# A change to a kernel

A Trainium2 kernel in raw Bass. Each change is traced through the code before it is run; then its result is given, and at the end why.

## The inputs

From the reference program:

~~~python
kernel_name = 'mk_gnn_preln_d2_gnn_r8_310ea3'
~~~

The reference program's inputs, by name, type and shape:

~~~text
x: float32 [6250, 64]
src: int32 [206250]
dst: int32 [206250]
L0_gnn_W1: float32 [64, 128]
L0_gnn_b1: float32 [128]
L0_gnn_W2: float32 [128, 128]
L0_gnn_b2: float32 [128]
L0_gnn_W3: float32 [128, 128]
L0_gnn_b3: float32 [128]
L0_gnn_W4: float32 [128, 64]
L0_gnn_b4: float32 [64]
L1_gnn_WM1: float32 [64, 128]
L1_gnn_bM1: float32 [128]
L1_gnn_WM2: float32 [128, 128]
L1_gnn_bM2: float32 [128]
L1_gnn_WM3: float32 [128, 64]
L1_gnn_bM3: float32 [64]
L1_gnn_WU1: float32 [128, 128]
L1_gnn_bU1: float32 [128]
L1_gnn_WU2: float32 [128, 128]
L1_gnn_bU2: float32 [128]
L1_gnn_WU3: float32 [128, 64]
L1_gnn_bU3: float32 [64]
~~~

## The kernel

This version passes the check below. Parts that the changes do not touch are left out, as marked.

~~~python
import numpy as np
import concourse.bass as bass
from concourse import mybir
from contextlib import ExitStack
FP32 = mybir.dt.float32
BF16 = mybir.dt.bfloat16
I32 = mybir.dt.int32
I16 = mybir.dt.int16
FP32R = mybir.dt.float32r
FP16 = mybir.dt.float16
U16 = mybir.dt.uint16
U8 = mybir.dt.uint8
# ... lines 13 to 16 left out
P = 128
N = 6250
E = 206250
F = 64
H = 128
NW = -(-N // P)
NCH = -(-E // P)
EP = (NCH + 1) * P
NPIV = -(-NCH // P)
FAR = 64 * P
RUN = 64
# ... lines 28 to 34 stand in the diff
GROUP = 32
GROUPS = P // GROUP
HOT_RING = 5
CNT_RING = 3
# ... lines 39 to 43 left out
STEP = 4
SPANS = [(0, 2), (2, 6)] + [(w, min(w + 2 * STEP, NW)) for w in range(6, NW, 2 * STEP)]
PIECE = 7
# ... lines 47 to 53 stand in the diff
    def sb(self, name, shape, dt=FP32):
        return self.ctx.enter_context(self.nc.sbuf_tensor(f"{self.tag}_{name}", shape, dt))
    def ps(self, name, shape, dt=FP32):
        return self.ctx.enter_context(self.nc.psum_tensor(f"{self.tag}_{name}", shape, dt))
    def sem(self, name):
        return self.sems.enter_context(self.nc.semaphore(f"{self.tag}_{name}"))
# ... lines 60 to 64 left out
    return max(g for g, first in enumerate(FIRST_PAIR) if first <= u)
# ... lines 66 to 80 left out
def build(nc, sems, dram, a, xres, sums, keys, seen_sums, ident, load_rest):
    with Phase(nc, "build", sems) as ph:
        sb = ph.sb
# ... lines 84 to 90 stand in the diff
        node = sb("node", [P, NW])
        node_half = sb("node_half", [P, NW])
        grid_lo = sb("grid_lo", [P, P], BF16)
        grid_a = sb("grid_a", [P, NA], BF16)
        ones = sb("ones", [P, P])
# ... lines 96 to 98 left out
        small_b = sb("small_b", [P, P], BF16)
# ... lines 100 to 110 left out
        rows = sb("rows", [P, NW, P], I16)
# ... lines 112 to 127 left out
        ps_out = [ph.ps(f"ps_out{i}", [P, 2, 256]) for i in range(2)]
# ... lines 129 to 167 left out
        with nc.Block() as block:
            @block.sync
            def _(sp):
# ... lines 171 to 179 left out
                for i in range(A_RING):
                    sp.wait_ge(stored[i], 16 * PIECES * len(range(i, NU, A_RING)))
            @block.gpsimd
            def _(pool):
# ... lines 184 to 186 left out
                nc.gpsimd.memset(ones[:, :], 1.0).then_inc(consts, 1)
# ... lines 188 to 190 left out
                nc.gpsimd.iota(grid_lo[:, :], [[1, P]], 0, 0, **kw).then_inc(consts, 1)
                nc.gpsimd.iota(grid_a[:, :], [[1, NA]], 0, 0, **kw).then_inc(consts, 1)
# ... lines 193 to 199 stand in the diff
                                                     bass.IndirectOffsetOnAxis(ap=row_i[:, w:w + 1], axis=0)
                                                     ).then_inc(rows_early if early else rows_in[g], 16)
                def gather_edges(g, lo, hi):
                    pool.wait_ge(starts_known, g + 1)
                    for w in range(lo, hi):
                        nc.gpsimd.indirect_dma_start(edges[:, w, :, :].rearrange("p e k -> p (e k)"), None, a["edges"],
                                                     bass.IndirectOffsetOnAxis(ap=start_i[:, w:w + 1], axis=0)
                                                     ).then_inc(edges_in[g], 16)
# ... lines 208 to 217 stand in the diff
                gather_rows(2, half, SPANS[2][1])
                gather_edges(2, *SPANS[2])
                for t in range(base(NU)):
                    for g in range(2, len(SPANS)):
                        lo, hi = SPANS[g]
# ... lines 223 to 232 left out
            def _(dve):
                v = nc.vector
                done = [0]
                def link(ins):
                    done[0] += 1
                    ins.then_inc(links, 1)
                    dve.wait_ge(links, done[0])
# ... lines 240 to 279 left out
                def match(hot, grid, k, width, u, c, n):
                    shape = [P, n, width // 2, 2]
# ... lines 282 to 350 left out
                for u in range(1, NU):
                    if u > 1:
                        chunk_hots(u, 0, P)
                    for q in range(GROUPS):
# ... lines 355 to 359 left out
                        for g in range(2, len(SPANS)):
                            if (u, q) == (FIRST_PAIR[g] - 1, 0):
                                find_keys(g)
                            if g >= 3 and (u, q) == (FIRST_PAIR[g] - 3, 0):
                                find_starts(g)
# ... lines 365 to 371 stand in the diff
                    act.wait_ge(counted, b + 1)
                    if u >= KEY_RING:
                        act.wait_ge(hot_ready, GROUPS * (u - KEY_RING + 1))
                    nc.scalar.activation(keys_t[:, u % KEY_RING, :, :, :], ps_key[b % CNT_RING][:, :, :, None].broadcast_to([P, 2, P, 2]),
                                         ACT.Identity).then_inc(keys_copied, 1)
                def copy_counts(u, k):
                    b = base(u) + k
                    if k == 0 and u >= A_RING:
                        act.wait_ge(stored[u % A_RING], 16 * PIECES * (u // A_RING))
# ... lines 381 to 442 left out
            def _(pe):
                def turn_keys(u, bank):
                    pe.wait_ge(keyed, group_of(u) + 1)
                    for k in range(2):
                        last = nc.tensor.transpose(ps_key[bank][:, k, :], keys[:, k, 2 * u:2 * u + 2, :].rearrange("p w e -> p (w e)"),
                                                   ident_b[:, :])
                    return last
                def count(u, k):
# ... lines 451 to 458 left out
                    for odd in range(2):
                        kind = (BF16, FP16)[odd]
                        for j, c in enumerate(d[odd::2]):
# ... lines 462 to 464 left out
                            for t in range(both(u)):
                                e = slice(t * RUN, (t + 1) * RUN)
                                last = nc.tensor.matmul(ps_cnt[b % CNT_RING][:, t, j * NW:(j + 1) * NW],
                                                        hot_lo[s % HOT_RING][e, c % GROUP, :].bitcast(kind),
                                                        hot_a[u % 2][e, c, 0:NW].bitcast(kind),
                                                        start=(c == d[0]), stop=(c == d[-1]))
                    last.then_inc(counted, 1)
# ... lines 472 to 478 stand in the diff
                                pe.wait_ge(part2, PIECES)
                                pe.wait_ge(tags, 5)
                            if u >= 2:
# ... lines 482 to 490 stand in the diff
                pe.wait_ge(piv_hot, 1)
                for j in range(NPIV):
                    last = nc.tensor.matmul(ps_hist, piv_lo[:, j, :], piv_hi[:, j, :], start=(j == 0), stop=(j == NPIV - 1))
                last.then_inc(hist_out, 1)
                pe.wait_ge(hist_ready, 1)
                nc.tensor.matmul(ps_row, tri[:, :], hist[:, :], start=True, stop=False)
                nc.tensor.matmul(ps_row, ones[:, :], hist_sum[:, :], start=False, stop=True).then_inc(ranked, 1)
                pe.wait_ge(consts, 9)
                turn_keys(0, 2).then_inc(first_turned, 1)
                def take_off(q, w, parts, last):
# ... lines 501 to 503 left out
                    ins.then_inc(last, 1)
# ... lines 505 to 514 left out
                for q, w in enumerate(sevenths):
# ... lines 516 to 518 left out
                    pe.wait_ge(part1, min(PIECES, q + PIECES - 1))
# ... lines 520 to 529 left out
                use(NU - 1, 0, both(NU - 1) * (NW + 1))
def counts_of(pattern):
    table, seen = [], {}
    for engine in pattern:
# ... lines 534 to 539 stand in the diff
EXPAND = counts_of([("dve", "act")[(e % PIECES) % 2] if e else "pool" for e in range(2 * BLOCKS * PIECES)])
def windows(b):
    return slice(4 * b, min(4 * b + 4, NW))
def columns(b):
    return slice(4 * b * P, min(4 * b + 4, NW) * P)
def net(nc, sems, dram, xres, sums, hT, keys, seen_sums, ident, W, Bc, left, out):
# ... lines 546 to 552 stand in the diff
        xT = sb("xT", [P, 512])
        h1_parts = sb("h1_parts", [P, 512], FP32R)
        wm_high = sb("wm_high", [P, H], I32)
        wm = [sb(f"wm{i}", [P, H], FP32R) for i in range(2)]
        hid = [sb(f"hid{i}", [P, 512]) for i in range(3)]
        high = sb("high", [P, 4, H], I32)
        mid = sb("mid", [P, 4, F])
        h1 = sb("h1", [P, 4, F])
        squares = sb("squares", [P, 4, F])
# ... lines 562 to 567 stand in the diff
        tally = sb("tally", [P, 4, NW])
        totals = sb("totals", [P, 2])
# ... lines 570 to 586 stand in the diff
            ph.sem("norm_" + n) for n in ("sum", "mean", "centre", "square", "sqsum", "root", "inverse", "done"))
        h1_high, h1_split, wm_ready = (ph.sem("p1_" + n) for n in ("h1_high", "h1_split", "wm_ready"))
        turned1, h1_copied, product_m1, relu_m1, product_m2, relu_m2, out_m3, y_ready, y_high, y_split = (
            ph.sem("p1_" + n) for n in ("turned", "h1_copied", "product_m1", "relu_m1", "product_m2", "relu_m2", "out_m3",
                                        "y_ready", "y_high", "y_split"))
# ... lines 592 to 598 stand in the diff
        checks = ph.sem("check_steps")
# ... lines 600 to 602 left out
        check_out = ph.sem("check_out")
        def pieces(number):
            return range(number * BLOCKS * PIECES, (number + 1) * BLOCKS * PIECES)
        chain = pieces(1)[1:PIECES]
# ... lines 607 to 612 stand in the diff
                eng.wait_ge(used, e - WIDE_RING + 1)
            n = nb(e)
            return issue(expanded[e % WIDE_RING][:, 0:n, :, :].rearrange("p w a d -> p (w a d)"),
                         raw[e % RAW_RING][:, 0:n, :, :].rearrange("p w a d -> p (w a d)"))
        def store(sp, b):
            w = windows(b)
            sp.wait_ge(r_ready, b + 1)
            sp.dma_start(out[:, w.start * F:w.stop * F].rearrange("p (w f) -> p w f", f=F), xres[:, w, :]).then_inc(stored, 16)
        with nc.Block() as block:
            @block.sync
            def _(sp):
                for e in range(2 * BLOCKS * PIECES):
                    if e >= RAW_RING:
                        engine, n = EXPAND[e - RAW_RING]
                        sp.wait_ge(grown[engine], n)
# ... lines 628 to 636 left out
                sp.wait_ge(stored, 16 * BLOCKS)
            @block.gpsimd
            def _(pool):
                nc.gpsimd.memset(ones[:, :], 1.0).then_inc(check_consts, 1)
                nc.gpsimd.iota(node[:, :], [[P, NW]], TAG, 1, allow_small_or_imprecise_dtypes=True).then_inc(check_consts, 1)
                done = [0]
                def link(ins):
# ... lines 644 to 651 stand in the diff
                    link(nc.gpsimd.tensor_scalar(source, keys[:, 1, w, :], 0.0, None, ALU.is_ge))
                    link(nc.gpsimd.tensor_tensor(inside, source, inside, ALU.mult))
                    link(nc.gpsimd.tensor_scalar(source, keys[:, 1, w, :], float(P), None, ALU.mult))
                    link(nc.gpsimd.tensor_tensor(source, source, keys[:, 0, w, :], ALU.add))
                    link(nc.gpsimd.tensor_tensor(source, source, inside, ALU.mult))
                    for half in (32, 16, 8, 4, 2):
                        link(nc.gpsimd.tensor_tensor(tagged[:, :, :, 0:half], tagged[:, :, :, 0:half], tagged[:, :, :, half:2 * half],
# ... lines 659 to 664 stand in the diff
                def grow(e):
                    expand(dve, v.tensor_copy, e).then_inc(grown["dve"], 1)
                v.memset(eps[:, :], 1e-5).then_inc(eps_set, 1)
                def split_weights():
                    twice = W["L1_gnn_WM1_twice"]
                    v.tensor_scalar(wm_high[:, :], twice[:, :].bitcast(I32), -4096, None, ALU.bitwise_and).then_inc(wm_ready, 1)
# ... lines 671 to 698 stand in the diff
                        n = w.stop - w.start
                        wide = [P, n, F]
                        def st(k):
                            return stats[:, k, 0:n, None].broadcast_to(wide)
                        if i == 0:
                            dve.wait_ge(used, PIECES * (b + 1))
                            if b:
# ... lines 706 to 714 stand in the diff
                                dve.wait_ge(y_split, b)
                            v.tensor_tensor(mid[:, 0:n, :], ps_f[:, 0:n, :], Bc["L0_gnn_b4"][:, None, :].broadcast_to(wide),
                                            ALU.add).then_inc(x1_half, 1)
                            dve.wait_ge(x1_half, b + 1)
                            v.tensor_tensor(xres[:, w, :], xres[:, w, :], mid[:, 0:n, :], ALU.add).then_inc(x1_ready, 1)
                            dve.wait_ge(x1_ready, b + 1)
                            v.tensor_reduce(stats[:, 0, 0:n], xres[:, w, :], AX.X, ALU.add).then_inc(n_sum, 1)
                            dve.wait_ge(n_sum, b + 1)
                            v.tensor_scalar(stats[:, 1, 0:n], stats[:, 0, 0:n], 1.0 / F, None, ALU.mult).then_inc(n_mean, 1)
# ... lines 724 to 726 left out
                            v.tensor_tensor(h1[:, 0:n, :], xres[:, w, :], st(1), ALU.subtract).then_inc(n_centre, 1)
                        if i == 2:
                            dve.wait_ge(n_square, b + 1)
                            v.tensor_reduce(stats[:, 2, 0:n], squares[:, 0:n, :], AX.X, ALU.add).then_inc(n_sqsum, 1)
# ... lines 731 to 783 left out
                def compare():
                    dve.wait_ge(tallied, PIECES)
                    dve.wait_ge(check_consts, 2)
                    v.scalar_tensor_tensor(tally[:, 2, :], tally[:, 0, :], float(TAG), tally[:, 1, :], ALU.mult, ALU.add).then_inc(checks, 1)
                    dve.wait_ge(checks, 1)
                    v.tensor_tensor(tally[:, 3, :], tally[:, 2, :], node[:, :], ALU.add).then_inc(checks, 1)
                    v.tensor_reduce(totals[:, 0:1], tally[:, 0, :], AX.X, ALU.add).then_inc(checks, 1)
                    dve.wait_ge(checks, 3)
                    v.tensor_tensor(tally[:, 2, :], tally[:, 3, :], seen_sums[:, :, 0], ALU.not_equal).then_inc(checks, 1)
                    dve.wait_ge(checks, 4)
                    v.tensor_reduce(totals[:, 1:2], tally[:, 2, :], AX.X, ALU.add).then_inc(checked, 1)
                def flag_rest():
                    dve.wait_ge(check_out, 1)
                    v.tensor_scalar(wrong[:, :], ps_check[0:1, 0:1], float(E), None, ALU.not_equal).then_inc(checks, 1)
                    dve.wait_ge(checks, 5)
                    v.scalar_tensor_tensor(left[:, :], ps_check[0:1, 1:2], 0.0, wrong[:, :], ALU.is_gt, ALU.max).then_inc(checks, 1)
                    dve.wait_ge(checks, 6)
                for e in [*pieces(0), *pieces(1)]:
                    if e + AHEAD < pieces(1).stop and EXPAND[e + AHEAD][0] == "dve" and e not in chain:
# ... lines 803 to 811 stand in the diff
                        stage1(b, i)
                    else:
                        stage2(b - BLOCKS, i)
                    if e == pieces(1)[PIECES - 1]:
# ... lines 816 to 821 left out
            def _(act):
                def grow(e):
                    expand(act, lambda to, x: nc.scalar.activation(to, x, ACT.Identity), e).then_inc(grown["act"], 1)
# ... lines 825 to 846 stand in the diff
                    w = windows(b)
                    n = w.stop - w.start
                    if i == 0:
                        act.wait_ge(product3, b + 1)
                        relu(hid[0][:, 0:n * P], ps_m[:, 0:n * P], "L0_gnn_b3", relu3)
# ... lines 852 to 874 left out
                for e in [*pieces(0), *pieces(1)]:
# ... lines 876 to 882 left out
                    if e in chain and EXPAND[e + AHEAD][0] == "act":
                        grow(e + AHEAD)
                for i in range(PIECES):
                    stage2(BLOCKS - 1, i)
            @block.tensor
# ... lines 888 to 931 stand in the diff
                    for k in range(PIECE):
                        c = i * PIECE + k
                        for ps, lo in ((ps_hi, 0), (ps_lo, H)):
                            last = nc.tensor.matmul(ps[(b + 1) % 2][:, 0:n * P], first[:, c, lo:lo + H],
                                                    expanded[e % WIDE_RING][:, 0:n, k, :], start=(c == 0), stop=(c == NW - 1))
                    last.then_inc(used, 1)
                def use2(e):
                    b, i = (e // PIECES) % BLOCKS, e % PIECES
                    engine, count = EXPAND[e]
                    pe.wait_ge(grown[engine], count)
                    if i == 0 and b < 2:
                        pe.wait_ge(x_ready, BLOCKS - 1 + b)
# ... lines 944 to 948 left out
                    for k in range(PIECE):
                        c = i * PIECE + k
                        last = nc.tensor.matmul(ps_hi[b % 2][:, 0:n * P], second[:, c, :], expanded[e % WIDE_RING][:, 0:n, k, :],
                                                start=(c == 0), stop=(c == NW - 1))
                    last.then_inc(used, 1)
                def stage1(b, i):
                    if 0 <= b < BLOCKS:
                        w = windows(b)
                        n = w.stop - w.start
                        if i == 0:
                            pe.wait_ge(x_ready, b + 1)
                            if b:
                                pe.wait_ge(relu_m2, b)
                            mm(ps_m[:, 0:n * P], W["L0_gnn_W3"][:, :], xT[:, 0:n * P]).then_inc(product3, 1)
                        if i == 1:
                            pe.wait_ge(relu3, b + 1)
                            if b:
                                pe.wait_ge(y_ready, b)
# ... lines 967 to 975 stand in the diff
                            pe.wait_ge(n_done, b + 1)
                            if b:
                                pe.wait_ge(h1_copied, b)
                            for j in range(n):
                                last = nc.tensor.transpose(ps_t[0:F, j * P:(j + 1) * P], h1[:, j, :], ident[:, :])
                            last.then_inc(turned1, 1)
                        if i == 5:
                            pe.wait_ge(h1_split, b + 1)
                            for k in range(2):
                                last = nc.tensor.matmul(ps_m[:, 0:n * P], wm[k][:, :], h1_parts[:, 0:n * P], start=(k == 0), stop=(k == 1))
                            last.then_inc(product_m1, 1)
                        if i == 6:
                            pe.wait_ge(relu_m1, b + 1)
                            mm(ps_m[:, 0:n * P], W["L1_gnn_WM2"][:, :], hid[1][:, 0:n * P]).then_inc(product_m2, 1)
                    if i == 0 and 0 <= b - 1 < BLOCKS:
# ... lines 991 to 995 left out
                        for j in range(n):
                            last = mm(ps_f[:, j, :], hid[2][:, j * P:(j + 1) * P], W["L1_gnn_WM3"][:, :])
                        last.then_inc(out_m3, 1)
                def stage2(b, i):
# ... lines 1000 to 1011 left out
                    if i == 6:
# ... lines 1013 to 1015 left out
                        for j in range(n):
                            last = mm(ps_f[:, j, :], hid[1][:, j * P:(j + 1) * P], W["L1_gnn_WU3"][:, :])
# ... lines 1018 to 1032 left out
def general(nc, sems, a, ident, W, Bc, left, out):
    with Phase(nc, "any", sems) as ph:
        sb = ph.sb
# ... lines 1036 to 1039 left out
        parts64 = parts[:, :, :, :].rearrange("p w t f -> p (w t f)")[:, 0:NW * 3 * F].rearrange(
# ... lines 1041 to 1054 left out
        xT = sb("xT", [P, P])
        hid = [sb(f"hid{i}", [P, P]) for i in range(2)]
        ps_message = ph.ps("ps_message", [P, 3 * H])
        ps_out = [ph.ps(f"ps_out{i}", [P, 3 * H]) for i in range(2)]
        ps_t = ph.ps("ps_t", [P, P])
# ... lines 1060 to 1067 left out
        mlp_ready, turned, xt_ready, product, relued, last_out, finished = (
            ph.sem("mlp_" + n) for n in ("ready", "turned", "xt_ready", "product", "relued", "last_out", "finished"))
        h64, z64 = feat[:, :, 0:F], feat[:, :, F:H]
        sums = [(parts64, F, h64, True), (parts[:, :, :, :], H, feat[:, :, :], True), (parts64, F, z64, False)]
# ... lines 1072 to 1081 left out
        with nc.Block() as block:
# ... lines 1083 to 1107 left out
                def link(ins):
                    done[0] += 1
                    ins.then_inc(links, 1)
                    dve.wait_ge(links, done[0])
# ... lines 1112 to 1165 left out
                            link(v.tensor_tensor(rest[:, w, :], ps_f[:, 0:wide], Bc["L0_gnn_b2r"][:, :], ALU.add))
# ... lines 1167 to 1219 left out
            def _(pe):
                def add_columns(k):
                    p, width, acc, with_self = sums[k]
                    with pe.Fori(0, NCH) as i:
                        pe.wait_ge(hot_ready, i * 2 + (2 * k * NCH + 2))
                        for c in range(NW):
                            last = nc.tensor.matmul(parted(ps_message[:, 0:3 * width], width), src_hot[:, c, :], p[:, c, :, :],
# ... lines 1227 to 1233 left out
                def network(k):
                    h, width, hidden, last, wide = nets[k]
# ... lines 1236 to 1255 left out
_INS = ["x", "src", "dst",
# ... lines 1257 to 1259 left out
def gnn(nc, a, out):
    with ExitStack() as ctx:
        def sb(name, shape, dt=FP32):
            return ctx.enter_context(nc.sbuf_tensor(name, shape, dt))
        dram = {"counts": nc.dram_tensor("edge_counts", [PIECES, P, NW, PIECE * P], U8).ap()}
        left = sb("left", [1, 1], I32)
        ident = sb("identity", [P, P])
        xres = sb("xres", [P, NW, F])
        hT = sb("hT", [P, NW * P])
        sums = hT[:, NW * (P - FX):NW * P].rearrange("p (w f) -> p w f", f=FX)
        keys = sb("keys", [P, 2, 2 * NU, RUN], BF16)
# ... lines 1271 to 1288 stand in the diff
            def _(pool):
                kw = dict(allow_small_or_imprecise_dtypes=True)
# ... lines 1291 to 1293 left out
            def _(dve):
                dve.wait_ge(idx, 2)
                nc.vector.tensor_scalar(ident[:, :], ramp[:, :], lane[:, 0:1], None, ALU.is_equal).then_inc(idx, 1)
                dve.wait_ge(idx, 3)
        def load_rest(sp):
            def row(name):
                w = a[name].shape[0]
# ... lines 1301 to 1310 stand in the diff
                    sp.dma_start(Bc[name][:, :], a[name].rearrange("(f o) -> f o", o=1)).then_inc(loaded, 16)
            sp.dma_start(Bc["L0_gnn_b2r"][:, :], row("L0_gnn_b2")).then_inc(loaded, 16)
            sp.wait_ge(loaded, 16 * loads)
        build(nc, ctx, dram, a, xres, sums, keys, seen_sums, ident, load_rest)
        net(nc, ctx, dram, xres, sums, hT, keys, seen_sums, ident, W, Bc, left, out)
# ... lines 1316 to 1337 left out
~~~

## The check

Each version is built for the chip and then run in the instruction-level simulator with its race detector on. The run must end, and the outputs must be finite and agree with the reference within bounds. A version can fail by a data race, a semaphore race, a deadlock, NaN or inf, wrong values, a read of memory that it has not written, or a refusal by the build. The simulator fills memory that was never written with NaN and refuses most reads of bytes that still belong to an earlier tile.

## Change 1, to the kernel above

~~~diff
--- before.py
+++ after.py
@@ -28,7 +28,8 @@
 NU = -(-NW // 2)
 NA = NW + NW % 2
 FX = F + 1
-FXP = 196
+FT = F + 2
+FXP = 3 * FT
 TAG = 8192
 SMALLEST = 2.0 ** -9
 FP16_OF_BF16_ONE = 1.875
@@ -47,7 +48,7 @@
 PIECES = NW // PIECE
 BLOCKS = -(-NW // 4)
 FIRST_PAIR = [lo // 2 for lo, hi in SPANS]
-assert NW <= 49 and 2 * P * NU < FAR and NW % PIECE == 0
+assert 4 * 512 <= NW * (P - FX) and NW <= 49 and 2 * P * NU < FAR and NW % PIECE == 0
 class Phase:
     def __init__(self, nc, tag, sems):
         self.nc, self.tag, self.ctx, self.sems = nc, tag, ExitStack(), sems
@@ -84,7 +85,8 @@
         h64 = sums[:, :, 0:F]
         xin = xres[:, :, :]
         parts_pad = sb("parts_pad", [P, NW, FXP], BF16)
-        parts64 = parts_pad[:, :, 0:3 * FX].rearrange("p w (t f) -> p w t f", f=FX)
+        parts66 = parts_pad[:, :, :].rearrange("p w (t f) -> p w t f", f=FT)
+        parts64 = parts66[:, :, :, 1:F + 1]
         ramp = sb("ramp", [P, P])
         part = sb("part", [P, 1])
         node64 = sb("node64", [P, NW])
@@ -193,7 +195,7 @@
                 nc.gpsimd.memset(keys[:, :, NW:2 * NU, :], -1.0).then_inc(consts, 1)
                 nc.gpsimd.iota(tag_parts[:, 0, :], [[0, NW]], 0, 1, **kw).then_inc(tags, 1)
                 nc.gpsimd.iota(tag_parts[:, 1, :], [[P, NW]], TAG, 0, **kw).then_inc(tags, 1)
-                nc.gpsimd.memset(parts64[:, :, 2, F:FX], 0.0).then_inc(tags, 1)
+                nc.gpsimd.memset(parts66[:, :, 2, 0:FT:F + 1], 0.0).then_inc(tags, 1)
                 def gather_rows(g, lo, hi, early=False):
                     for w in range(lo, hi):
                         nc.gpsimd.indirect_dma_start(rows[:, w, :], None, a["dst_rows"],
@@ -208,10 +210,11 @@
                 pool.wait_ge(rows_known, 1)
                 gather_rows(0, *SPANS[0])
                 gather_rows(1, *SPANS[1])
+                gather_edges(0, *SPANS[0])
                 pool.wait_ge(tags, 3)
                 for t in range(2):
-                    nc.gpsimd.tensor_scalar(parts64[:, :, t, F], tag_parts[:, t, :], 1 / SMALLEST, None, ALU.mult).then_inc(tags, 1)
-                gather_edges(0, *SPANS[0])
+                    nc.gpsimd.tensor_scalar(parts66[:, :, t, 0:FT:F + 1], tag_parts[:, t, :, None].broadcast_to([P, NW, 2]), 1 / SMALLEST,
+                                            None, ALU.mult).then_inc(tags, 1)
                 half = SPANS[2][0] + STEP
                 gather_rows(2, SPANS[2][0], half, early=True)
                 gather_edges(1, *SPANS[1])
@@ -365,7 +368,8 @@
                 for u in range(NU - 3, NU):
                     total_pair(u)
                 dve.wait_ge(totalled, NU)
-                link(v.tensor_copy(seen_sums[:, :, :], sums[:, :, F:FX]))
+                v.tensor_copy(seen_sums[:, 0:NW:2, :], sums[:, 0:NW:2, 0:1])
+                link(v.tensor_copy(seen_sums[:, 1:NW:2, :], sums[:, 1:NW:2, F:FX]))
             @block.scalar
             def _(act):
                 def copy_keys(u, b):
@@ -472,7 +476,8 @@
                 def use(u, lo, hi):
                     for t in range(lo, hi):
                         w, c = 2 * u + t // (NW + 1), t % (NW + 1)
-                        to = ps_out[u % 2][:, w % 2, 0:3 * FX]
+                        to = ps_out[u % 2][:, w % 2, 0:3 * FX].rearrange("p (t f) -> p t f", f=FX)
+                        with_check = slice(w % 2, w % 2 + FX)
                         if t == 0:
                             pe.wait_ge(copied, base(u + 1))
                             if u == 0:
@@ -482,9 +487,9 @@
                                 pe.wait_ge(totalled, u - 1)
                         if c < NW:
                             last = nc.tensor.matmul(to, cnts[u % A_RING][:, w % 2, c, :],
-                                                    parts_pad[:, c, 0:3 * FX], start=(c == 0), stop=False)
+                                                    parts66[:, c, :, with_check], start=(c == 0), stop=False)
                         else:
-                            last = nc.tensor.matmul(to, small_b[:, :], parts_pad[:, w, 0:3 * FX],
+                            last = nc.tensor.matmul(to, small_b[:, :], parts66[:, w, :, with_check],
                                                     start=False, stop=True)
                         if c == NW:
                             last.then_inc(summed_out, 1)
@@ -534,6 +539,7 @@
         seen[engine] = seen.get(engine, 0) + 1
         table.append((engine, seen[engine]))
     return table
+TALLIES = {0: (0, 1, 2, 3), 1: (4, 5), 2: (6,)}
 RAW_RING = 4
 WIDE_RING = 3
 AHEAD = 2
@@ -546,7 +552,7 @@
     with Phase(nc, "net", sems) as ph:
         sb = ph.sb
         first = sb("first", [P, NW, 2 * H], FP32R)
-        h0 = sums[:, :, 0:F]
+        flat_sums = sums.rearrange("p w f -> p (w f)")
         second = sb("second", [P, NW, 2 * F], FP32R)
         raw = [sb(f"raw{i}", [P, 4, PIECE, P], U8) for i in range(RAW_RING)]
         expanded = [sb(f"wide{i}", [P, 4, PIECE, P], FP32R) for i in range(WIDE_RING)]
@@ -562,6 +568,8 @@
         stats = sb("stats", [P, 5, 4])
         eps = sb("eps", [P, 1])
         high_f = high[:, :, :].bitcast(FP32)
+        biased = [hT[:, i * 512:(i + 1) * 512].rearrange("p (w f) -> p w f", f=H) for i in range(2)]
+        cut = [hT[:, (2 + i) * 512:(3 + i) * 512].rearrange("p (w f) -> p w f", f=H) for i in range(2)]
         ones = sb("ones", [P, P])
         node = sb("node", [P, NW])
         tagged = sb("tagged", [P, 2, PIECE, RUN])
@@ -570,17 +578,20 @@
         wrong = sb("wrong", [1, 1])
         ps_hi = [ph.ps(f"ps_hi{i}", [P, 512]) for i in range(2)]
         ps_lo = [ph.ps(f"ps_lo{i}", [P, 512]) for i in range(2)]
-        ps_m = ph.ps("ps_m", [P, 512])
-        ps_t = ph.ps("ps_t", [P, 512])
+        ps_mt = ph.ps("ps_mt", [P, 2, 512])
+        ps_m, ps_t = ps_mt[:, 0, :], ps_mt[:, 1, :]
         ps_ft = ph.ps("ps_ft", [P, 512])
+        ps_check = ph.ps("ps_check", [P, 512])
         ps_f = ps_ft[:, 0:4 * F].rearrange("p (w f) -> p w f", f=F)
-        ps_in = (ps_t, ps_ft)
-        ps_check = ph.ps("ps_check", [P, 2])
+        ps_mid = (ps_hi[0], ps_lo[0])
+        ps_in = (ps_ft, ps_check)
         raw_in = [ph.sem(f"raw_in{i}") for i in range(RAW_RING)]
         grown = {e: ph.sem(f"grown_by_{e}") for e in ("act", "dve", "pool")}
         used = ph.sem("piece_used")
-        turned, xt_ready, product_a, relu_a, product_b, relu_b, back_out, split_done = (
-            ph.sem("mlp0_" + n) for n in ("turned", "xt_ready", "product_a", "relu_a", "product_b", "relu_b", "back_out", "split_done"))
+        turned, xt_ready, product_a, relu_a, product_b, biased_ready, cut_ready, high_done, split_done = (
+            ph.sem("mlp0_" + n) for n in ("turned", "xt_ready", "product_a", "relu_a", "product_b", "biased", "cut", "high_done",
+                                          "split_done"))
+        own_added = ph.sem("p1_own_added")
         x_half, x_ready, product3, relu3, out4, x1_half, x1_ready = (
             ph.sem("p1_" + n) for n in ("x_half", "x_ready", "product3", "relu3", "out4", "x1_half", "x1_ready"))
         n_sum, n_mean, n_centre, n_square, n_sqsum, n_root, n_inv, n_done = (
@@ -592,7 +603,6 @@
         z_half, z_ready, product_u1, relu_u1, product_u2, relu_u2, out_u3, r_half, r_ready = (
             ph.sem("p2_" + n) for n in ("z_half", "z_ready", "product_u1", "relu_u1", "product_u2", "relu_u2", "out_u3",
                                         "r_half", "r_ready"))
-        high_ready = ph.sem("high_ready")
         eps_set = ph.sem("eps_set")
         stored = ph.sem("result_stored")
         check_consts = ph.sem("check_constants")
@@ -607,6 +617,20 @@
         def nb(e):
             b = (e // PIECES) % BLOCKS
             return min(4, NW - 4 * b)
+        def halves(b):
+            n = windows(b).stop - windows(b).start
+            return n - n // 2, n // 2
+        def features_of(w, rows):
+            return flat_sums[:, w * FX + 1:w * FX + 1 + rows]
+        def half(b):
+            return slice(2 * P * (b % 2), 2 * P * (b % 2 + 1))
+        def slot(b, j):
+            at = (j % 2) * halves(b)[0] + j // 2
+            return slice(at * P, (at + 1) * P)
+        def own_tiles(e):
+            b, i = e // PIECES, e % PIECES
+            return [(j, (4 * b + j) % PIECE) for j in range(nb(e)) if (4 * b + j) // PIECE == i]
+        own_pieces = [e for e in pieces(0) if own_tiles(e)]
         def expand(eng, issue, e):
             eng.wait_ge(raw_in[e % RAW_RING], 16 * (e // RAW_RING + 1))
             if e >= WIDE_RING:
@@ -644,8 +668,17 @@
                     done[0] += 1
                     ins.then_inc(pool_steps, 1)
                     pool.wait_ge(pool_steps, done[0])
-                expand(pool, nc.gpsimd.tensor_copy, 0).then_inc(grown["pool"], 1)
-                for i in range(PIECES):
+                def add_own(b):
+                    for e in pieces(0)[b * PIECES:(b + 1) * PIECES]:
+                        if e not in own_pieces:
+                            continue
+                        engine, count = EXPAND[e]
+                        pool.wait_ge(grown[engine], count)
+                        for j, k in own_tiles(e):
+                            tile = expanded[e % WIDE_RING][:, j, k, :]
+                            last = nc.gpsimd.tensor_tensor(tile, tile, ident[:, :], ALU.add)
+                        last.then_inc(own_added, 1)
+                def tally_keys(i):
                     w = slice(i * PIECE, (i + 1) * PIECE)
                     inside, source = tagged[:, 0, :, :], tagged[:, 1, :, :]
                     nc.gpsimd.tensor_scalar(inside, keys[:, 1, w, :], float(NW), None, ALU.is_lt)
@@ -659,6 +692,11 @@
                                                      ALU.add))
                     nc.gpsimd.tensor_tensor(tally[:, 0:2, w], tagged[:, :, :, 0], tagged[:, :, :, 1], ALU.add).then_inc(tallied, 1)
                     pool.wait_ge(tallied, i + 1)
+                expand(pool, nc.gpsimd.tensor_copy, 0).then_inc(grown["pool"], 1)
+                for b in range(BLOCKS):
+                    add_own(b)
+                    for i in TALLIES.get(b, ()):
+                        tally_keys(i)
             @block.vector
             def _(dve):
                 v = nc.vector
@@ -671,28 +709,29 @@
                     dve.wait_ge(wm_ready, 1)
                     v.tensor_copy(wm[0][:, :], wm_high[:, :].bitcast(FP32)).then_inc(wm_ready, 1)
                     v.tensor_tensor(wm[1][:, :], twice[:, :], wm_high[:, :].bitcast(FP32), ALU.subtract).then_inc(wm_ready, 1)
-                def copy0(b):
-                    n = (windows(b).stop - windows(b).start) * P
-                    dve.wait_ge(turned, b + 1)
-                    if b:
-                        dve.wait_ge(product_a, b)
-                    v.tensor_copy(xT[0:F, 0:n], ps_in[b % 2][0:F, 0:n]).then_inc(xt_ready, 1)
+                def bias0(b):
+                    n = windows(b).stop - windows(b).start
+                    dve.wait_ge(product_b, b + 1)
+                    if b >= 2:
+                        dve.wait_ge(split_done, b - 1)
+                    v.tensor_tensor(biased[b % 2][:, 0:n, :], ps_mid[b % 2][:, 0:n * P].rearrange("p (w f) -> p w f", f=H),
+                                    Bc["L0_gnn_b2r"][:, None, :].broadcast_to([P, n, H]), ALU.add).then_inc(biased_ready, 1)
+                    dve.wait_ge(biased_ready, b + 1)
+                    if b >= 2:
+                        dve.wait_ge(high_done, b - 1)
+                    v.tensor_scalar(cut[b % 2][:, 0:n, :].bitcast(I32), biased[b % 2][:, 0:n, :].bitcast(I32), -4096, None,
+                                    ALU.bitwise_and).then_inc(cut_ready, 1)
                 def split0(b):
                     w = windows(b)
                     n = w.stop - w.start
-                    ps = ps_lo[b % 2][:, 0:n * P].rearrange("p (w f) -> p w f", f=P)
-                    dve.wait_ge(back_out, b + 1)
-                    if b:
-                        dve.wait_ge(split_done, b)
-                    v.tensor_scalar(high[:, 0:n, :], ps.bitcast(I32), -4096, None, ALU.bitwise_and).then_inc(high_ready, 1)
-                    dve.wait_ge(high_ready, b + 1)
-                    v.tensor_copy(first[:, w, 0:H], high_f[:, 0:n, :])
-                    v.tensor_tensor(first[:, w, H:2 * H], ps, high_f[:, 0:n, :], ALU.subtract).then_inc(split_done, 1)
-                for s in range(BLOCKS + 3):
+                    dve.wait_ge(high_done, b + 1)
+                    v.scalar_tensor_tensor(first[:, w, H:2 * H], biased[b % 2][:, 0:n, :], 0.0, first[:, w, 0:H].bitcast(FP32),
+                                           ALU.max, ALU.subtract).then_inc(split_done, 1)
+                for s in range(BLOCKS + 1):
                     if s < BLOCKS:
-                        copy0(s)
-                    if 0 <= s - 3:
-                        split0(s - 3)
+                        bias0(s)
+                    if s:
+                        split0(s - 1)
                 def stage1(b, i):
                     if 0 <= b < BLOCKS:
                         w = windows(b)
@@ -706,9 +745,9 @@
                                 dve.wait_ge(product3, b)
                             else:
                                 dve.wait_ge(product_a, BLOCKS)
-                            v.tensor_tensor(xT[:, 0:n * P], ps_hi[(b + 1) % 2][:, 0:n * P], hT[:, columns(b)], ALU.add).then_inc(x_half, 1)
+                            v.tensor_copy(xT[:, 0:n * P], ps_lo[(b + 1) % 2][:, 0:n * P]).then_inc(x_half, 1)
                             dve.wait_ge(x_half, b + 1)
-                            v.tensor_tensor(xT[:, 0:n * P], xT[:, 0:n * P], ps_lo[(b + 1) % 2][:, 0:n * P], ALU.add).then_inc(x_ready, 1)
+                            v.tensor_tensor(xT[:, 0:n * P], xT[:, 0:n * P], ps_hi[(b + 1) % 2][:, 0:n * P], ALU.add).then_inc(x_ready, 1)
                         if i == 1:
                             dve.wait_ge(out4, b + 1)
                             if b:
@@ -803,9 +842,9 @@
                         grow(e + AHEAD)
                     if e == 3:
                         split_weights()
-                    if e == 2 * PIECES + 6:
+                    if e == 3 * PIECES + 3:
                         compare()
-                    if e == 4 * PIECES:
+                    if e == 5 * PIECES:
                         flag_rest()
                     b, i = e // PIECES - 1, e % PIECES
                     if b < BLOCKS:
@@ -825,22 +864,38 @@
                 def relu(to, ps, name, done):
                     nc.scalar.activation(to, ps, ACT.Relu, bias=Bc[name][:, 0:1]).then_inc(done, 1)
                 act.wait_ge(eps_set, 1)
+                def copy0(b):
+                    at = slice(half(b).start, half(b).start + halves(b)[0] * P)
+                    rows = P if halves(b)[1] else F
+                    act.wait_ge(turned, b + 1)
+                    if b >= 2:
+                        act.wait_ge(product_a, b - 1)
+                    nc.scalar.activation(xT[0:rows, at], ps_in[b % 2][0:rows, 0:halves(b)[0] * P], ACT.Identity).then_inc(xt_ready, 1)
+                def relu0(b):
+                    first_n, second_n = halves(b)
+                    act.wait_ge(product_a, b + 1)
+                    if b >= 2:
+                        act.wait_ge(product_b, b - 1)
+                    banks = 2 if second_n else 1
+                    n = first_n * P
+                    relu(hid[b % 2][:, 0:banks * n].rearrange("p (t n) -> p t n", t=banks),
+                         ps_mt[:, 0:banks, 0:n], "L0_gnn_b1", relu_a)
+                def high0(b):
+                    w = windows(b)
+                    act.wait_ge(cut_ready, b + 1)
+                    nc.scalar.activation(first[:, w, 0:H], cut[b % 2][:, 0:w.stop - w.start, :], ACT.Relu).then_inc(high_done, 1)
+                copy0(0)
+                copy0(1)
                 for s in range(BLOCKS + 2):
-                    b = s - 1
-                    if 0 <= b < BLOCKS:
-                        n = (windows(b).stop - windows(b).start) * P
-                        act.wait_ge(product_a, b + 1)
-                        if b >= 2:
-                            act.wait_ge(product_b, b - 1)
-                        relu(hid[b % 2][:, 0:n], ps_m[:, 0:n], "L0_gnn_b1", relu_a)
-                    b = s - 2
-                    if 0 <= b < BLOCKS:
-                        n = (windows(b).stop - windows(b).start) * P
-                        act.wait_ge(product_b, b + 1)
-                        relu(hT[:, columns(b)], ps_hi[b % 2][:, 0:n], "L0_gnn_b2", relu_b)
-                for e in pieces(0)[0:AHEAD]:
-                    if EXPAND[e][0] == "act":
-                        grow(e)
+                    if s < BLOCKS:
+                        relu0(s)
+                    if s == BLOCKS + 1:
+                        grow(1)
+                    if 0 <= s - 2:
+                        high0(s - 2)
+                    if s + 2 < BLOCKS:
+                        copy0(s + 2)
+                assert [e for e in pieces(0)[0:AHEAD] if EXPAND[e][0] == "act"] == [1]
                 def stage1(b, i):
                     if not 0 <= b < BLOCKS:
                         return
@@ -888,44 +943,51 @@
             def _(pe):
                 def mm(*args, **kw):
                     return nc.tensor.matmul(*args, start=True, stop=True)
-                for s in range(BLOCKS + 3):
-                    b = s
+                def turn0(b):
+                    n = windows(b).stop - windows(b).start
+                    if b >= 2:
+                        pe.wait_ge(xt_ready, b - 1)
+                    for j in range(0, n, 2):
+                        rows, at = min(2, n - j) * F, j // 2 * P
+                        last = nc.tensor.transpose(ps_in[b % 2][0:rows, at:at + P], features_of(4 * b + j, rows), ident[:, :])
+                    last.then_inc(turned, 1)
+                def layer0(b):
+                    at = half(b).start
+                    pe.wait_ge(xt_ready, b + 1)
+                    if b:
+                        pe.wait_ge(relu_a, b)
+                    for t, n in enumerate(halves(b)):
+                        if n:
+                            e = slice(t * F, (t + 1) * F)
+                            last = mm(ps_mt[:, t, 0:n * P], W["L0_gnn_W1_twice"][e, :], xT[e, at:at + n * P])
+                    last.then_inc(product_a, 1)
+                def nodes0(b):
+                    pe.wait_ge(relu_a, b + 1)
+                    if b >= 2:
+                        pe.wait_ge(biased_ready, b - 1)
+                    for j in range(windows(b).stop - windows(b).start):
+                        last = mm(ps_mid[b % 2][:, j * P:(j + 1) * P], hid[b % 2][:, slot(b, j)], W["L0_gnn_W2"][:, :])
+                    last.then_inc(product_b, 1)
+                turn0(0)
+                turn0(1)
+                for b in range(BLOCKS + 1):
                     if b < BLOCKS:
-                        if b >= 2:
-                            pe.wait_ge(xt_ready, b - 1)
-                        for j, w in enumerate(range(windows(b).start, windows(b).stop)):
-                            last = nc.tensor.transpose(ps_in[b % 2][0:F, j * P:(j + 1) * P], h0[:, w, :], ident[:, :])
-                        last.then_inc(turned, 1)
-                    b = s - 1
-                    if 0 <= b < BLOCKS:
-                        n = (windows(b).stop - windows(b).start) * P
-                        pe.wait_ge(xt_ready, b + 1)
-                        if b:
-                            pe.wait_ge(relu_a, b)
-                        mm(ps_m[:, 0:n], W["L0_gnn_W1"][:, :], xT[0:F, 0:n]).then_inc(product_a, 1)
-                    b = s - 2
-                    if 0 <= b < BLOCKS:
-                        n = (windows(b).stop - windows(b).start) * P
-                        pe.wait_ge(relu_a, b + 1)
-                        if b >= 2:
-                            pe.wait_ge(relu_b, b - 1)
-                        mm(ps_hi[b % 2][:, 0:n], W["L0_gnn_W2"][:, :], hid[b % 2][:, 0:n]).then_inc(product_b, 1)
-                    b = s - 3
-                    if 0 <= b < BLOCKS:
-                        pe.wait_ge(relu_b, b + 1)
-                        if b >= 2:
-                            pe.wait_ge(split_done, b - 1)
-                        for j, w in enumerate(range(windows(b).start, windows(b).stop)):
-                            last = nc.tensor.transpose(ps_lo[b % 2][:, j * P:(j + 1) * P], hT[:, w * P:(w + 1) * P], ident[:, :])
-                        last.then_inc(back_out, 1)
+                        layer0(b)
+                    if b:
+                        nodes0(b - 1)
+                    if b + 2 < BLOCKS:
+                        turn0(b + 2)
                 def use1(e):
                     b, i = (e // PIECES) % BLOCKS, e % PIECES
                     engine, count = EXPAND[e]
-                    pe.wait_ge(grown[engine], count)
+                    if e in own_pieces:
+                        pe.wait_ge(own_added, own_pieces.index(e) + 1)
+                    else:
+                        pe.wait_ge(grown[engine], count)
                     if b == 0:
-                        pe.wait_ge(split_done, max(BLOCKS - 1, -(-(i + 1) * PIECE // 4)))
+                        pe.wait_ge(split_done, -(-(i + 1) * PIECE // 4))
                     if i == 0 and b == 1:
-                        pe.wait_ge(relu_b, BLOCKS)
+                        pe.wait_ge(biased_ready, BLOCKS)
                     if i == 0 and b >= 2:
                         pe.wait_ge(x_ready, b - 1)
                     n = nb(e)
@@ -967,9 +1029,9 @@
                             for j in range(n):
                                 last = mm(ps_f[:, j, :], hid[0][:, j * P:(j + 1) * P], W["L0_gnn_W4"][:, :])
                             last.then_inc(out4, 1)
-                            if b == 2:
+                            if b == 3:
                                 pe.wait_ge(checked, 1)
-                                mm(ps_check[:, :], ones[:, :], totals[:, :]).then_inc(check_out, 1)
+                                mm(ps_check[:, 0:2], ones[:, :], totals[:, :]).then_inc(check_out, 1)
                         if i == 4:
                             if b == 0:
                                 pe.wait_ge(wm_ready, 3)
@@ -1271,18 +1333,21 @@
         seen_sums = sb("seen_sums", [P, NW, 1])
         W, Bc = {}, {}
         ROWS = ("L0_gnn_b4", "L1_gnn_bM3", "L1_gnn_bU3")
+        TWICE = ("L0_gnn_W1", "L1_gnn_WM1")
         for name in _INS[3:]:
             if a[name].shape.__len__() == 2:
-                W[name] = sb("w_" + name, list(a[name].shape))
-                if name == "L1_gnn_WM1":
-                    W["L1_gnn_WM1_twice"] = sb("w_twice", [P, H])
+                if name in TWICE:
+                    W[name + "_twice"] = sb("w_twice_" + name, [P, H])
+                    W[name] = W[name + "_twice"][0:F, :]
+                else:
+                    W[name] = sb("w_" + name, list(a[name].shape))
             elif name in ROWS:
                 Bc[name] = sb("b_" + name, [P, a[name].shape[0]])
             else:
                 Bc[name] = sb("b_" + name, [a[name].shape[0], 1])
         Bc["L0_gnn_b2r"] = sb("b_L0_gnn_b2r", [P, H])
         loaded = ctx.enter_context(nc.semaphore("weights_loaded"))
-        loads = len(_INS) - 3 + 1 + 2
+        loads = len(_INS) - 3 + 1 + len(TWICE)
         idx = ctx.enter_context(nc.semaphore("index_ready"))
         with nc.sbuf_tensor("eye_ramp", [P, P], FP32) as ramp, nc.sbuf_tensor("eye_lane", [P, 1], FP32) as lane, nc.Block() as block:
             @block.gpsimd
@@ -1301,10 +1366,11 @@
                 return a[name].rearrange("(o f) -> o f", o=1).broadcast_to([P, w])
             for name in _INS[3:]:
                 if name in W:
-                    sp.dma_start(W[name][:, :], a[name]).then_inc(loaded, 16)
-                    if name == "L1_gnn_WM1":
+                    if name in TWICE:
                         for half in range(2):
-                            sp.dma_start(W["L1_gnn_WM1_twice"][half * F:(half + 1) * F, :], a[name]).then_inc(loaded, 16)
+                            sp.dma_start(W[name + "_twice"][half * F:(half + 1) * F, :], a[name]).then_inc(loaded, 16)
+                    else:
+                        sp.dma_start(W[name][:, :], a[name]).then_inc(loaded, 16)
                 elif name in ROWS:
                     sp.dma_start(Bc[name][:, :], row(name)).then_inc(loaded, 16)
                 else:
~~~

### Trace

1. The diff, hunk by hunk. Numbers: NW=49, NU=25, FX=65, PIECES=7, BLOCKS=13; the last block has one window.
- Constants: FT=66, FXP 196 to 198; an assert that 2048 floats fit below `sums`.
- Build: `parts66` is [P,49,3,66]; `parts64` is its columns 1..64.
- Pool: memset and two tag writes go to columns 0 and 65; `gather_edges(0)` moves before the tag writes.
- DVE: `seen_sums` comes from column 0 (even w) and column 64 (odd w).
- PE `use`: moving operand is `parts66[:, c, :, with_check]`.
- Net buffers: `biased` and `cut` in hT[0:2048]; `ps_mt` takes two banks; `ps_check` is a full bank; `ps_mid`, `ps_in`.
- Semaphores: biased_ready, cut_ready, high_done and own_added are new; relu_b, back_out and high_ready go.
- Pool: `add_own`, tallies interleaved by `TALLIES`.
- DVE: `bias0`/`split0`; stage1 x without hT; compare at e=24, flag_rest at e=35.
- ACT: `copy0`, `relu0`, `high0`, `grow(1)`. PE: `turn0`, `layer0`, `nodes0`, `use1` waits, check matmul at b==3.
- Weights: W1 and WM1 each stored twice.

2. Is every column of `parts66` written before PE reads it? Columns 1..64 come through `parts64`, whose writing lines are left out. Slice 0:66:65 names 0 and 65. The memset (t=2) gives tags 3, and the two tensor_scalars give 4 and 5. PE waits `tags, 5` at the first `use`. Moving the tags behind `gather_edges(0, *SPANS[0])` makes them wait for starts_known 1. That comes from the DVE's `find_starts`, behind ScalarE's comparison of rows gathered earlier, and no printed line makes it depend on tags.

3. Layout of the sums. For w even, `with_check` is 0:65: check in column 0, features in 1..64. For w odd it is 1:66: features in 0..63, check in 64. The matmul output and operand are both [P,3,65]. `features_of(4b,128)` covers flat 65w+1..65w+128: 64 features of w, then flat 65(w+1)..65(w+1)+63, exactly the odd window's features. At w=48 rows=64. `seen_sums` takes 25 even and 24 odd elements, which is all 49. The first copy has no increment, but the VectorE queue is strict FIFO by the Trainium skill's PSUM page, and the second copy is linked. The `total_pair` body is left out.

4. Do `biased`/`cut` overwrite sums that PE still reads? sums starts at 49*63=3087; the new views end at 2048. They are disjoint. The reader of hT `columns(b)` in stage1's x addition is gone, replaced by the identity in the count tile.

5. PSUM: hi 2, lo 2, mt 2, ft 1, check 1 make eight banks of 2 KiB, 16 KiB in all. That fits, and each half of `ps_mt` is one bank.

6. Layer 0 semantics. `turn0` puts pairs at columns 0 and 128: rows 0..63 hold windows j=0,2 and rows 64..127 hold j=1,3. `layer0` multiplies rows e of `W1_twice` with the same rows of xT, so both operands start at 0 or both at 64. The two row tiles write different banks, `ps_mt[:, 0]` and `[:, 1]`; that matters because the Trainium skill's PSUM page reports collisions of row tiles in one bank. `relu0` writes hid at t*256+(j//2)*128; `slot` gives (j%2)*2+j//2, in agreement. For b=12, halves=(1,0): rows=64, one matmul, banks=1, slot 0. `nodes0` yields [node, H], and the bias b2r is a row broadcast over partitions, which fits.

7. Rings. xT half b%2: `copy0(b)` waits product_a b-1, the reader b-2. ps_in: `turn0(b)` waits xt_ready b-1. hid: `relu0` waits product_b b-1. ps_mid: `nodes0` waits biased_ready b-1. ps_mt: `layer0` waits relu_a b. biased: split_done b-1. cut: high_done b-1. Each waits for exactly the user two rounds back, or one for ps_mt.

8. Could the four queues lock?
- PE: turn0(0), turn0(1), layer0(0), turn0(2), layer0(1), nodes0(0), turn0(3), layer0(2), nodes0(1), turn0(4), layer0(3), nodes0(2).
- ACT: copy0(0), copy0(1), relu0(0), copy0(2), relu0(1), copy0(3), relu0(2), high0(0), copy0(4).
- relu0(2) needs product_a 3 and product_b 1, both earlier on PE without needing it. high0(0) needs cut_ready 1, after nodes0(0). copy0(4) needs turned 5; before it nodes0(1) needs relu_a 2, which is met.
- DVE split0(0) needs high_done 1; bias0(2) needs product_b 3, whose layer0(3) needs relu_a 3 and xt_ready 4, both issued before.
- Tail: s=14 runs `grow(1)`, waiting only raw_in[1], then high0(12). The assert holds since EXPAND[1] is act.
No cycle appears.

9. Arithmetic of the split: masking 12 bits keeps the sign, so relu of `cut` is the cut of relu. `split0` computes max(biased,0) minus high after `high_done, b + 1`, so high plus low is the activated value. `bias0` has one PSUM input; split0 has two SBUF inputs from partition 0.

10. `use1` waits. Piece i reads windows to 7i+6: i=0 needs 2 blocks, i=1 needs 4, i=6 needs 13; ceil((i+1)*7/4) gives these. Dropping the floor of 12: b=0 writes ps_hi[1]/ps_lo[1], while ps_mid uses index 0, so DVE's bias reads do not meet them. b=1 writes index 0 after biased_ready 13.

11. `add_own`: b=0 has piece 0 with k=0..3; b=1 has e=7 (windows 4,5,6; k=4,5,6) and e=8 (window 7, k=0); b=12 has window 48 in piece 6, k=6. Tile [:, j, k, :] is the diagonal source/destination tile. Pool waits grown; PE waits own_added index+1, in ascending order on one queue. A slot's refill waits for used e+1, after PE. `use2` pieces are expanded afresh without the identity, as wanted. Input FP32R beside FP32 on Pool: the output type was already written there by `expand(pool, ...)`; the Trainium skill does not say more of float32r as an elementwise input.

12. Check path: tally 6 comes after add_own(2), whose piece is e=15, grown by DVE at its e=13. DVE's compare at e=24 waits tallied 7, already possible. PE's wait for checked lies at block 3, i=1, about e=29; flag_rest at e=35 follows. PE had waited xt_ready 13 before, so `ps_check` has no open reader.

13. Stage1 start: block 0 waits used 7 (split_done 13) and product_a 13 before xT is rewritten. One PSUM input per instruction. ps_m is free after relu_a 13, ps_ft after xt_ready 13.

14. Weights: the two TWICE names add one load each, plus b2r: names+1+2 equals the DMAs issued. Space: parts_pad grows 196 bytes, and the separate WM1 tile saves 512, so build shrinks.

15. No fault found. The riskiest access is Pool's in-place addition on `expanded`, closed by `pe.wait_ge(own_added, own_pieces.index(e) + 1)`; next is the early start of `use1`, closed by its split_done wait and the index-1 banks. The remaining doubt rests on left-out readers of `sums` and `h64`. A pass is forecast.

Verdict before the run: it passes the check (chance of passing: 83 in 100).

### Result

The version passed the check. It also gave the right result on a Trainium2 chip.

## Why change 1 passed

A near version failed with a data race:

~~~text
PsumBankConflict: PSUM bank conflict (core 0): Activation READ(net_ps_ft) and the earlier PE WRITE(net_ps_ft) both use PSUM bank 6, partitions 0-31, and nothing orders them: the earlier instruction is PE instruction #8826 and engine Activation is only synchronized with PE instructions through #8824.
Prior Instruction I-13240 :  PE Matmult out=[dt.float32@net_ps_ft_set+384:[[512, 128], [1, 128]]] in=[dt.float32@identity_set:[[128, 128], [1, 128]], dt.float32@hT_set+3478:[[6272, 128], [1, 128]]] start_tensor_calc=True stop_tensor_calc=True is_transpose=True tile_size=(128, 128) tile_position=(0, 0)  update:S[net_mlp0_turned]++1
[cut]
~~~

From that version to this one (the hunks that bear on the fault; 4 others are left out):

~~~diff
--- before.py
+++ after.py
@@ -581,7 +582,8 @@
         ps_m, ps_t = ps_mt[:, 0, :], ps_mt[:, 1, :]
         ps_ft = ph.ps("ps_ft", [P, 512])
+        ps_check = ph.ps("ps_check", [P, 512])
         ps_f = ps_ft[:, 0:4 * F].rearrange("p (w f) -> p w f", f=F)
         ps_mid = (ps_hi[0], ps_lo[0])
-        ps_check = ph.ps("ps_check", [P, 2])
+        ps_in = (ps_ft, ps_check)
         raw_in = [ph.sem(f"raw_in{i}") for i in range(RAW_RING)]
         grown = {e: ph.sem(f"grown_by_{e}") for e in ("act", "dve", "pool")}
@@ -874,5 +871,5 @@
                     if b >= 2:
                         act.wait_ge(product_a, b - 1)
-                    nc.scalar.activation(xT[0:rows, at], ps_ft[0:rows, at], ACT.Identity).then_inc(xt_ready, 1)
+                    nc.scalar.activation(xT[0:rows, at], ps_in[b % 2][0:rows, 0:halves(b)[0] * P], ACT.Identity).then_inc(xt_ready, 1)
                 def relu0(b):
                     first_n, second_n = halves(b)
@@ -883,18 +880,20 @@
                     n = first_n * P
                     relu(hid[b % 2][:, 0:banks * n].rearrange("p (t n) -> p t n", t=banks),
-                         ps_mt[:, 0:banks, half(b).start:half(b).start + n], "L0_gnn_b1", relu_a)
+                         ps_mt[:, 0:banks, 0:n], "L0_gnn_b1", relu_a)
                 def high0(b):
                     w = windows(b)
                     act.wait_ge(cut_ready, b + 1)
                     nc.scalar.activation(first[:, w, 0:H], cut[b % 2][:, 0:w.stop - w.start, :], ACT.Relu).then_inc(high_done, 1)
+                copy0(0)
+                copy0(1)
                 for s in range(BLOCKS + 2):
                     if s < BLOCKS:
-                        copy0(s)
-                    if 0 <= s - 1 < BLOCKS:
-                        relu0(s - 1)
+                        relu0(s)
                     if s == BLOCKS + 1:
                         grow(1)
                     if 0 <= s - 2:
                         high0(s - 2)
+                    if s + 2 < BLOCKS:
+                        copy0(s + 2)
                 assert [e for e in pieces(0)[0:AHEAD] if EXPAND[e][0] == "act"] == [1]
                 def stage1(b, i):
@@ -950,16 +949,16 @@
                         pe.wait_ge(xt_ready, b - 1)
                     for j in range(0, n, 2):
-                        rows, at = min(2, n - j) * F, half(b).start + j // 2 * P
-                        last = nc.tensor.transpose(ps_ft[0:rows, at:at + P], features_of(4 * b + j, rows), ident[:, :])
+                        rows, at = min(2, n - j) * F, j // 2 * P
+                        last = nc.tensor.transpose(ps_in[b % 2][0:rows, at:at + P], features_of(4 * b + j, rows), ident[:, :])
                     last.then_inc(turned, 1)
                 def layer0(b):
                     at = half(b).start
                     pe.wait_ge(xt_ready, b + 1)
-                    if b >= 2:
-                        pe.wait_ge(relu_a, b - 1)
+                    if b:
+                        pe.wait_ge(relu_a, b)
                     for t, n in enumerate(halves(b)):
                         if n:
                             e = slice(t * F, (t + 1) * F)
-                            last = mm(ps_mt[:, t, at:at + n * P], W["L0_gnn_W1_twice"][e, :], xT[e, at:at + n * P])
+                            last = mm(ps_mt[:, t, 0:n * P], W["L0_gnn_W1_twice"][e, :], xT[e, at:at + n * P])
                     last.then_inc(product_a, 1)
                 def nodes0(b):
@@ -970,11 +969,13 @@
                         last = mm(ps_mid[b % 2][:, j * P:(j + 1) * P], hid[b % 2][:, slot(b, j)], W["L0_gnn_W2"][:, :])
                     last.then_inc(product_b, 1)
-                for s in range(BLOCKS + 2):
-                    if s < BLOCKS:
-                        turn0(s)
-                    if 0 <= s - 1 < BLOCKS:
-                        layer0(s - 1)
-                    if 0 <= s - 2:
-                        nodes0(s - 2)
+                turn0(0)
+                turn0(1)
+                for b in range(BLOCKS + 1):
+                    if b < BLOCKS:
+                        layer0(b)
+                    if b:
+                        nodes0(b - 1)
+                    if b + 2 < BLOCKS:
+                        turn0(b + 2)
                 def use1(e):
                     b, i = (e // PIECES) % BLOCKS, e % PIECES
~~~

The easiest place to break was the overlap of PE's transposes with ScalarE's copies in layer 0. The near version kept both generations in one bank, as two column halves of `ps_ft`. `turn0(1)` had no wait, because the wait stands under `if b >= 2`. So PE could write columns 256 onward while `copy0(0)` read columns 0 to 255.

The message's write starts at column 384 and reads hT element 3478 = 3087 + 65·6 + 1. That is window 6, so b=1, j=2: the second transpose of `turn0(1)`, instruction #8826. Activation was synchronized only through #8824, likely the last transpose of `turn0(0)`; the reader is then likely `copy0(0)`.

The deciding rule is in the message and in the Trainium skill's PSUM page: different engines conflict by bank and 32-partition quadrant, so disjoint columns do not help.

Here `ps_in = (ps_ft, ps_check)` puts `turn0(b)` and `turn0(b+1)` in different banks. Reuse of a bank waits for its reader through `pe.wait_ge(xt_ready, b - 1)`.

`ps_mt` had the same shape of hazard, with the wait `relu_a, b - 1` and halves of a bank; no run reports it. Now `if b: pe.wait_ge(relu_a, b)` puts `layer0(b)` after `relu0(b-1)`.

The trace in hindsight. Steps 5 and 7 decided it: eight whole banks, and waits that match each reuse. Neither step asked outright whether two generations share a bank, and step 15 ranked Pool's addition as the riskiest access instead.

Step 12 is false where it says of e=15 "grown by DVE at its e=13". `("dve", "act")[(e % PIECES) % 2]` with 15 % 7 = 1 gives act, so ScalarE grows it. Pool's wait goes by `EXPAND[e]`, so the conclusion stands.

Steps 2, 3 and 15 leaned on left-out lines: the writers of `parts64`, the `total_pair` body and the readers of `sums`. Step 11 left Pool's FP32R operand open. The pass in the simulator and the right result on the chip settle these for this kernel.

To carry over. When two engines are made to overlap on alternating PSUM buffers, check that the two generations lie in different banks, not just different columns of one, and that each bank's reuse waits for its last reader.
